# A change to a kernel

A Trainium2 kernel in Tile for eight cores. Each change is traced through the code before it is run; then its result is given, and at the end why.

## The inputs

From the reference program:

~~~python
kernel_name = 'mk_vit_tower_d1_tok_img1024_r4_f1b3a9'
~~~

The reference program's inputs, by name, type and shape, before any split over the cores:

~~~text
x: bfloat16 [32, 3, 96, 96]
L0_tok_W: bfloat16 [256, 768]
L0_tok_b: bfloat16 [256]
L0_tok_class_token: bfloat16 [1, 1, 256]
L0_tok_pos_embedding: bfloat16 [1, 37, 256]
L0_attn_ln1_w: bfloat16 [256]
L0_attn_ln1_b: bfloat16 [256]
L0_attn_q_w: bfloat16 [256, 256]
L0_attn_q_b: bfloat16 [256]
L0_attn_k_w: bfloat16 [256, 256]
L0_attn_k_b: bfloat16 [256]
L0_attn_v_w: bfloat16 [256, 256]
L0_attn_v_b: bfloat16 [256]
L0_attn_o_w: bfloat16 [256, 256]
L0_attn_o_b: bfloat16 [256]
L0_attn_ln2_w: bfloat16 [256]
L0_attn_ln2_b: bfloat16 [256]
L0_attn_fc_w: bfloat16 [1024, 256]
L0_attn_fc_b: bfloat16 [1024]
L0_attn_proj_w: bfloat16 [256, 1024]
L0_attn_proj_b: bfloat16 [256]
L0_ffn_gate_w: bfloat16 [16, 256]
L0_ffn_Wg: bfloat16 [16, 1024, 256]
L0_ffn_Wu: bfloat16 [16, 1024, 256]
L0_ffn_Wd: bfloat16 [16, 256, 1024]
L0_ffn_Sg: bfloat16 [512, 256]
L0_ffn_Su: bfloat16 [512, 256]
L0_ffn_Sd: bfloat16 [256, 512]
~~~

## The kernel

This version passes the check below.

~~~python
from concourse import mybir
import concourse.bass as bass
BF = mybir.dt.bfloat16
F32 = mybir.dt.float32
I32 = mybir.dt.int32
ALU = mybir.AluOpType
AF = mybir.ActivationFunctionType
ET = mybir.EngineType
AX = mybir.AxisListType.X
EPS = 1e-5
ALL = [list(range(8))]
LNEXP = "natural_log_exp_and_others"
GELU = "gelu_and_others"
def input_shard_spec():
    r = ("core_a", "core_b", "hbm")
    return {
        "x": (r, None, None, None),
        "L0_ffn_Wg": (r, None, None),
        "L0_ffn_Wu": (r, None, None),
        "L0_ffn_Wd": (r, None, None),
    }
def kernel(tc, ins, outs):
    nc = tc.nc
    with tc.sbuf_pool(name="sb", bufs=1) as sb, tc.psum_pool(name="ps", bufs=1) as ps:
        with tc.manual_schedule(engines={ET.PE, ET.Activation, ET.DVE}):
            body(tc, nc, sb, ps, ins, outs)
def body(tc, nc, sb, ps, ins, outs):
    V, A, G, T = nc.vector, nc.scalar, nc.gpsimd, nc.tensor
    def ap(n):
        h = ins[n]
        return h[tuple(slice(None) for _ in h.shape)]
    def t(shape, dt, name):
        return sb.tile(shape, dt, name=name)
    cnt = [0]
    cur = []
    def open_m(name, bufs):
        cm = tc.psum_pool(name=name, bufs=1)
        cur[:] = [cm, cm.__enter__(), bufs]
    def close_m():
        cur[0].__exit__(None, None, None)
    def pm(name):
        cnt[0] += 1
        return cur[1].tile([128, 512], F32, name=f"{name}{cnt[0]}", tag="m", bufs=cur[2])
    open_m("ma", 5)
    def ptw():
        cnt[0] += 1
        return ps.tile([128, 1024], BF, name=f"tw{cnt[0]}", tag="tw", bufs=1)
    def pw():
        cnt[0] += 1
        return ps.tile([128, 1024], BF, name=f"w{cnt[0]}", tag="w", bufs=2)
    def mm(out, lhsT, rhs, start, stop):
        return T.matmul(out, lhsT=lhsT, rhs=rhs, start=start, stop=stop, skip_group_check=True)
    def act(out, in_, func, **kw):
        return A.activation(out=out, in_=in_, func=func, **kw)
    A.preload_act_table_set(LNEXP)
    wz = t([128, 512], BF, "wz")
    V.memset(wz[:], 0.0)
    def warm(n, tag="tw"):
        cnt[0] += 1
        d = ps.tile([128, 512], F32, name=f"warm{cnt[0]}", tag=tag, bufs=1 if tag == "tw" else 2)
        for _ in range(n):
            mm(d[:], wz[:, 0:128], wz[:], True, True)
    def keep(z, n):
        for _ in range(n):
            mm(z[:], wz[:, 0:128], wz[:], False, False)
    idt = t([128, 128], BF, "idt")
    G.memset(idt[:], 0.0)
    G.affine_select(out=idt[:], in_=idt[:], pattern=[[-1, 128]], compare_op=ALU.not_equal, fill=1.0, base=0, channel_multiplier=1)
    Pm = t([39, 148], BF, "Pm")
    G.memset(Pm[:], 0.0)
    G.affine_select(out=Pm[:, 0:144], in_=Pm[:, 0:144], pattern=[[0, 4], [-1, 36]], compare_op=ALU.not_equal, fill=1.0, base=-1, channel_multiplier=1)
    G.affine_select(out=Pm[:, 0:144], in_=Pm[:, 0:144], pattern=[[0, 144]], compare_op=ALU.not_equal, fill=1.0, base=-37, channel_multiplier=1)
    G.affine_select(out=Pm[:, 144:148], in_=Pm[:, 144:148], pattern=[[0, 4]], compare_op=ALU.not_equal, fill=1.0, base=0, channel_multiplier=1)
    G.affine_select(out=Pm[:, 144:148], in_=Pm[:, 144:148], pattern=[[0, 4]], compare_op=ALU.not_equal, fill=1.0, base=-38, channel_multiplier=1)
    ones1 = t([1, 160], BF, "ones1")
    V.memset(ones1[:], 1.0)
    epst = t([128, 2], F32, "epst")
    V.memset(epst[:, 0:1], EPS)
    V.memset(epst[:, 1:2], EPS * EPS)
    def nat(name):
        return sb.tile([128, 4096], BF, name=name, tag=name[:3], bufs=1)
    xr = t([72, 16, 96], BF, "xr")
    nc.sync.dma_start(out=xr[:].rearrange("k p w -> k (p w)"), in_=ap("x").rearrange("b c (g p) w -> (b c g) (p w)", g=6))
    Wn = t([128, 2, 768], BF, "Wn")
    nc.sync.dma_start(out=Wn[:], in_=ap("L0_tok_W").rearrange("(h d) k -> d h k", h=2))
    ld = lambda out, in_: nc.sync.dma_start(out=out, in_=in_)
    posb = t([39, 256], BF, "posb")
    ld(posb[0:37, :], ap("L0_tok_pos_embedding")[0])
    ld(posb[37:38, :], ap("L0_tok_b").unsqueeze(0))
    ld(posb[38:39, :], ap("L0_tok_class_token")[0])
    qkvn = t([128, 3, 2, 256], BF, "qkvn")
    bqkv = t([1, 768], BF, "bqkv")
    for i, n in enumerate("qkv"):
        ld(qkvn[:, i], ap(f"L0_attn_{n}_w").rearrange("(h d) k -> d h k", h=2))
    for i, n in enumerate("qkv"):
        ld(bqkv[0:1, i * 256:i * 256 + 256], ap(f"L0_attn_{n}_b").unsqueeze(0))
    lnv = t([8, 128], BF, "lnv")
    for i, n in enumerate(["ln1_w", "ln1_b", "ln2_w", "ln2_b"]):
        ld(lnv[2 * i:2 * i + 2, :], ap("L0_attn_" + n).rearrange("(h d) -> h d", h=2))
    on = t([128, 2, 256], BF, "on")
    ld(on[:], ap("L0_attn_o_w").rearrange("(h d) k -> d h k", h=2))
    fcn = sb.tile([128, 8, 256], BF, name="fcn", tag="fcn", bufs=1)
    ld(fcn[:], ap("L0_attn_fc_w").rearrange("(c d) k -> d c k", d=128))
    pjn = sb.tile([128, 2, 1024], BF, name="pjn", tag="pjn", bufs=1)
    ld(pjn[:], ap("L0_attn_proj_w").rearrange("(h d) k -> d h k", h=2))
    ob = t([1, 256], BF, "ob")
    ld(ob[:], ap("L0_attn_o_b").unsqueeze(0))
    fcb = t([1, 1024], BF, "fcb")
    ld(fcb[:], ap("L0_attn_fc_b").unsqueeze(0))
    pjb = t([1, 256], BF, "pjb")
    ld(pjb[:], ap("L0_attn_proj_b").unsqueeze(0))
    gan = t([16, 256], BF, "gan")
    ld(gan[:], ap("L0_ffn_gate_w"))
    Wgt, Wut = nat("Wgn"), nat("Wun")
    Wgn = Wgt[:].rearrange("p (e c k) -> p e c k", e=2, c=8)
    Wun = Wut[:].rearrange("p (e c k) -> p e c k", e=2, c=8)
    Wdn = t([128, 2, 2, 1024], BF, "Wdn")
    Sgn = t([128, 4, 256], BF, "Sgn")
    Sun = t([128, 4, 256], BF, "Sun")
    Sdn = t([128, 2, 512], BF, "Sdn")
    for e in range(2):
        nc.sync.dma_start(out=Wgn[:, e], in_=ap("L0_ffn_Wg")[e].rearrange("(c d) k -> d c k", d=128))
        nc.sync.dma_start(out=Wun[:, e], in_=ap("L0_ffn_Wu")[e].rearrange("(c d) k -> d c k", d=128))
    nc.sync.dma_start(out=Sgn[:], in_=ap("L0_ffn_Sg").rearrange("(c d) k -> d c k", d=128))
    nc.sync.dma_start(out=Sun[:], in_=ap("L0_ffn_Su").rearrange("(c d) k -> d c k", d=128))
    nc.sync.dma_start(out=Sdn[:], in_=ap("L0_ffn_Sd").rearrange("(h d) k -> d h k", h=2))
    for e in range(2):
        nc.sync.dma_start(out=Wdn[:, e], in_=ap("L0_ffn_Wd")[e].rearrange("(h d) k -> d h k", h=2))
    units = []
    def evac(i, out, in_):
        if i % 2 == 0:
            V.tensor_copy(out=out, in_=in_)
        else:
            A.copy(out=out, in_=in_)
    def queue(dst, blocks):
        for k in range(0, len(blocks), 4):
            units.append((dst, k * 128, blocks[k:k + 4]))
    def pmb():
        cnt[0] += 1
        return cur[1].tile([128, 1024], BF, name=f"mw{cnt[0]}", tag="m", bufs=cur[2])
    def bg_pe(n=2, pool=pw):
        pt = pool()
        todo = [units.pop(0) for _ in range(n)]
        for j, src in enumerate(b for u in todo for b in u[2]):
            T.transpose(pt[:, j * 128:j * 128 + 128], src, idt[:])
        return pt, todo
    def bg_ev(eng, work):
        pt, todo = work
        assert all(u[0] is todo[0][0] for u in todo)
        k, n = todo[0][1], 512 * len(todo)
        evac(eng, todo[0][0][:, k:k + n], pt[:, 0:n])
    def bg(eng, n=2):
        bg_ev(eng, bg_pe(n))
    woT = t([128, 2, 256], BF, "woT")
    fcT = t([128, 8, 2, 128], BF, "fcT")
    pjT = t([128, 8, 256], BF, "pjT")
    WgT = t([128, 2, 8, 2, 128], BF, "WgT")
    WuT = t([128, 2, 8, 2, 128], BF, "WuT")
    WdT = t([128, 2, 8, 256], BF, "WdT")
    SgT = t([128, 4, 2, 128], BF, "SgT")
    SuT = t([128, 4, 2, 128], BF, "SuT")
    SdT = t([128, 4, 256], BF, "SdT")
    queue(fcT[:].rearrange("p c k n -> p (c k n)"), [fcn[:, c, kh * 128:kh * 128 + 128] for c in range(8) for kh in range(2)])
    queue(woT[:].rearrange("p k n -> p (k n)"), [on[:, dh, kh * 128:kh * 128 + 128] for kh in range(2) for dh in range(2)])
    queue(pjT[:].rearrange("p c d -> p (c d)"), [pjn[:, dh, c * 128:c * 128 + 128] for c in range(8) for dh in range(2)])
    for e in range(2):
        for dst, src in ((WgT, Wgn), (WuT, Wun)):
            queue(dst[:, e].rearrange("p c k n -> p (c k n)"), [src[:, e, c, kh * 128:kh * 128 + 128] for c in range(8) for kh in range(2)])
    queue(SgT[:].rearrange("p c k n -> p (c k n)"), [Sgn[:, c, kh * 128:kh * 128 + 128] for c in range(4) for kh in range(2)])
    queue(SuT[:].rearrange("p c k n -> p (c k n)"), [Sun[:, c, kh * 128:kh * 128 + 128] for c in range(4) for kh in range(2)])
    queue(SdT[:].rearrange("p c d -> p (c d)"), [Sdn[:, dh, c * 128:c * 128 + 128] for c in range(4) for dh in range(2)])
    for e in range(2):
        queue(WdT[:, e].rearrange("p c d -> p (c d)"), [Wdn[:, e, dh, c * 128:c * 128 + 128] for c in range(8) for dh in range(2)])
    warm(6)
    xo = t([72, 6, 16, 16], BF, "xo")
    xrv = xr[:].rearrange("k p (g q) -> k g p q", g=6)
    V.tensor_copy(out=xo[:, :, 0:8], in_=xrv[:, :, 0:8])
    A.copy(out=xo[:, 2:6, 8:16], in_=xrv[:, 2:6, 8:16])
    V.tensor_copy(out=xo[:, 0:2, 8:16], in_=xrv[:, 0:2, 8:16])
    xs = t([128, 2, 3, 148], BF, "xs")
    WT = t([128, 6, 256], BF, "WT")
    for ph in range(2):
        pt = pw()
        for g in range(6):
            T.transpose(pt[:, g * 72:g * 72 + 72], xo[:, g, 8 * ph:8 * ph + 8].rearrange("k p q -> k (p q)"), idt[0:72, 0:72])
        for c in range(3):
            evac(ph + c, xs[:, ph, c, 0:144].rearrange("p (b h g) -> p b h g", b=4, h=6),
                 pt[:, 0:432].rearrange("p (g b c h) -> p c b h g", g=6, b=4, c=3)[:, c])
    for i in range(3):
        pt = cur[1].tile([128, 1024], BF, name=f"wt{i}", tag="m", bufs=5)
        for j in range(2):
            for h in range(2):
                T.transpose(pt[:, j * 256 + h * 128:j * 256 + h * 128 + 128], Wn[:, h, (2 * i + j) * 128:(2 * i + j) * 128 + 128], idt[:])
        evac(i, WT[:, 2 * i:2 * i + 2].rearrange("p k d -> p (k d)"), pt[:, 0:512])
    wt4 = cur[1].tile([128, 1024], BF, name="wt4", tag="m", bufs=5)
    h0p = [pm("h0")[0:74, 0:256] for _ in range(2)]
    for g in range(2):
        mm(h0p[g], Pm[:, g * 74:g * 74 + 74], posb[:], True, False)
        n = 74 if g == 0 else 70
        for k in range(6):
            mm(h0p[g][0:n], xs[:, k % 2, k // 2, g * 74:g * 74 + n], WT[:, k], False, k == 5)
    wqkv = t([128, 2, 768], BF, "wqkv")
    wtl = []
    for i in range(3):
        pt = pw() if i < 2 else wt4
        wtl.append(pt)
        for kh in range(2):
            for dh in range(2):
                T.transpose(pt[:, kh * 256 + dh * 128:kh * 256 + dh * 128 + 128], qkvn[:, i, dh, kh * 128:kh * 128 + 128], idt[:])
    zA, zB = pm("zA"), pm("zB")
    pt = ptw()
    T.transpose(pt[:, 0:8], lnv[:], idt[0:8, 0:8])
    mm(zA[:], ones1[:, 0:128], bqkv[:, 0:512], True, False)
    for j in range(4):
        mm(zB[32 * j:32 * j + 32, :], ones1[:, 128:160], bqkv[:, 256:768], True, False)
    def stats(src, name):
        st = t([74, 2, 6], F32, name + "st")
        mv = t([74, 2, 2], F32, name + "mv")
        return st, mv
    def stat(src, st, mv, g):
        V.bn_stats(out=st[:, g], in_=src[g] if isinstance(src, list) else src[:, g])
        V.bn_aggr(out=mv[:, g], in_=st[:, g])
    lt = t([74, 2], F32, "lt")
    def rstd(mv, r, g, scale=1.0, bias=0):
        act(lt[:, g:g + 1], mv[:, g, 1:2], AF.Ln, scale=scale, bias=epst[0:74, bias:bias + 1])
        return act(r[:, g:g + 1], lt[:, g:g + 1], AF.Exp, scale=-0.5)
    def add_ln(x, a, b, st, mv, r):
        for g in range(2):
            V.tensor_tensor(out=x[:, g], in0=a[:, g], in1=b[g], op=ALU.add)
        for g in range(2):
            V.bn_stats(out=st[:, g], in_=x[:, g])
        for g in range(2):
            V.bn_aggr(out=mv[:, g], in_=st[:, g])
        act(lt[:], mv[:, :, 1], AF.Ln, scale=1.0, bias=epst[0:74, 0:1])
        act(r[:], lt[:], AF.Exp, scale=-0.5)
    st1, mv1 = stats(h0p, "l1")
    r1, r1x = t([74, 2], F32, "r1"), t([74, 2], F32, "r1x")
    xn = t([74, 2, 256], BF, "xn")
    h0 = t([74, 2, 256], F32, "h0")
    x1 = t([74, 2, 256], F32, "x1")
    for g in range(2):
        stat(h0p, st1, mv1, g)
        rstd(mv1, r1, g, 1.0 + EPS, 1)
    lnT = t([128, 8], F32, "lnT")
    V.tensor_copy(out=lnT[:], in_=pt[:, 0:8])
    def wq(i, eng):
        evac(eng, wqkv[:, :, i * 256:i * 256 + 256], wtl[i][:, 0:512].rearrange("p (k d) -> p k d", k=2))
    for g in range(2):
        V.tensor_scalar(out=xn[:, g], in0=h0p[g], scalar1=mv1[:, g, 0:1], scalar2=r1[:, g:g + 1], op0=ALU.subtract, op1=ALU.mult)
    wq(2, 1)
    wq(0, 1)
    wq(1, 1)
    keep(zA, 2)
    def featmajor(src, dst, wi, vonly=False):
        pt = ptw()
        for g in range(2):
            for kh in range(2):
                T.transpose(pt[:, kh * 148 + g * 74:kh * 148 + g * 74 + 74], src[:, g, kh * 128:kh * 128 + 128], idt[0:74, 0:74])
        for kh in range(2):
            s = pt[:, kh * 148:kh * 148 + 148]
            d = dst[:, kh, 0:148]
            if wi is None:
                if kh == 0:
                    V.tensor_copy(out=dst[:, :, 0:148], in_=pt[:, 0:296].rearrange("p (k n) -> p k n", k=2))
            elif kh == 0 or vonly:
                V.tensor_scalar(out=d, in0=s, scalar1=lnT[:, wi + kh:wi + kh + 1], scalar2=lnT[:, wi + 2 + kh:wi + 3 + kh], op0=ALU.mult, op1=ALU.add)
            else:
                act(d, s, AF.Identity, scale=lnT[:, wi + 1:wi + 2], bias=lnT[:, wi + 3:wi + 4])
    xnT = t([128, 2, 160], BF, "xnT")
    G.memset(xnT[:, :, 148:160], 0.0)
    featmajor(xn, xnT, 0, True)
    zV = pm("zV")
    mm(zV[:, 0:256], ones1[:, 0:128], bqkv[:, 512:768], True, False)
    for j in range(4):
        mm(zV[32 * j:32 * j + 32, 256:320], ones1[:, 128:160], bqkv[:, 64 * j:64 * j + 64], False, False)
    bg(0)
    for kh in range(2):
        mm(zA[:], xnT[:, kh, 0:128], wqkv[:, kh, 0:512], False, kh == 1)
    for kh in range(2):
        for j in range(4):
            mm(zB[32 * j:32 * j + 32, :], xnT[:, kh, 128:160], wqkv[:, kh, 256:768], False, kh == 1)
    for kh in range(2):
        mm(zV[:, 0:256], xnT[:, kh, 0:128], wqkv[:, kh, 512:768], False, kh == 1)
    for kh in range(2):
        for j in range(4):
            mm(zV[32 * j:32 * j + 32, 256:320], xnT[:, kh, 128:160], wqkv[:, kh, 64 * j:64 * j + 64], False, kh == 1)
    def phi_exp(z, n, name):
        e = t([128, n], BF, name + "e")
        act(e[:], z, AF.Exp)
        return e
    def phi_min(e):
        V.tensor_scalar(out=e[:], in0=e[:], scalar1=1.0, scalar2=None, op0=ALU.min)
    def phi(z, e, n, name):
        r = t([128, n], BF, name)
        V.scalar_tensor_tensor(out=r[:], in0=z, scalar=1.0, in1=e[:], op0=ALU.add, op1=ALU.max)
        return r
    vA = t([128, 17, 16], BF, "vA")
    vB = t([128, 17, 16], BF, "vB")
    G.memset(vA[:, 16, :], 1.0)
    G.memset(vB[:, 16, :], 1.0)
    eA = phi_exp(zA[:], 512, "qkA")
    ekB = phi_exp(zB[:, 0:256], 256, "kB")
    eqB = phi_exp(zV[:, 256:320], 64, "qB")
    A.copy(out=vA[:, 0:16, :], in_=zV[:, 0:256].rearrange("p (h e) -> p e h", h=16))
    A.copy(out=vB[:, 0:16, :], in_=zB[:, 256:512].rearrange("p (h e) -> p e h", h=16))
    bg(1)
    for g in range(2):
        A.copy(out=h0[:, g], in_=h0p[g])
    w1 = bg_pe(1)
    w2 = bg_pe(2, ptw)
    phi_min(eA)
    phi_min(ekB)
    qkA = phi(zA[:], eA, 512, "qkA")
    phi_min(eqB)
    jobs = [(qkA[:, 64 * c:64 * c + 64], qkA[:, 256:512], vA, V) for c in range(4)]
    prs, p2s, Sbs = {}, {}, {}
    def prod1(n):
        q, k, v, E = jobs[n]
        pr = sb.tile([128, 4, 16, 16], BF, name=f"pr{n}", tag="pr", bufs=5)
        E.tensor_tensor(out=pr[:], in0=q.rearrange("p (h d) -> p h d", h=4).unsqueeze(2).to_broadcast([128, 4, 16, 16]),
                        in1=k.rearrange("p (h d) -> p h d", h=16).unsqueeze(1).to_broadcast([128, 4, 16, 16]), op=ALU.mult)
        prs[n] = pr
    def sum1(n, S):
        for d in range(16):
            mm(S, idt[:], prs[n][:].rearrange("p h g d -> p (h g) d")[:, :, d], d == 0, d == 15)
        Sb = t([128, 4, 16], BF, f"Sb{n}")
        A.copy(out=Sb[:].rearrange("p h g -> p (h g)"), in_=S)
        Sbs[n] = Sb
    def prod2(n):
        q, k, v, E = jobs[n]
        p2 = sb.tile([128, 4, 17, 16], BF, name=f"p2{n}", tag="p2", bufs=5)
        E.tensor_tensor(out=p2[:], in0=Sbs[n][:].unsqueeze(2).to_broadcast([128, 4, 17, 16]),
                        in1=v[:].unsqueeze(1).to_broadcast([128, 4, 17, 16]), op=ALU.mult)
        p2s[n] = p2
    atA = t([128, 256], BF, "atA")
    atB = t([128, 64], BF, "atB")
    NDs = []
    def sum2(n):
        ND = pm("ND")
        NDs.append(ND)
        for d in range(16):
            mm(ND[:, 0:68], idt[:], p2s[n][:].rearrange("p h e g -> p (h e) g")[:, :, d], d == 0, d == 15)
    def norm(n):
        ndv = NDs[n][:, 0:68].rearrange("p (h e) -> p h e", e=17)
        rc = t([128, 4], F32, f"rc{n}")
        V.reciprocal(out=rc[:], in_=ndv[:, :, 16])
        at = atA[:, 64 * n:64 * n + 64] if n < 4 else atB[:]
        V.tensor_tensor(out=at.rearrange("p (h e) -> p h e", e=16), in0=ndv[:, :, 0:16], in1=rc[:].unsqueeze(2).to_broadcast([128, 4, 16]), op=ALU.mult)
    prod1(0)
    kB = phi(zB[:, 0:256], ekB, 256, "kB")
    qB = phi(zV[:, 256:320], eqB, 64, "qB")
    jobs.append((qB[:], kB[:], vB, G))
    prod1(4)
    sum1(0, pm("S")[:, 0:64])
    bg_ev(1, w1)
    w3 = bg_pe()
    prod1(1)
    prod1(2)
    sum1(1, pm("S")[:, 0:64])
    bg_ev(1, w3)
    prod2(0)
    prod1(3)
    sum1(2, pm("S")[:, 0:64])
    w3 = bg_pe()
    prod2(1)
    sum1(4, pm("S")[:, 0:64])
    prod2(4)
    sum1(3, pm("S")[:, 0:64])
    for g in range(2):
        rstd(mv1, r1x, g)
    for g in range(2):
        G.tensor_scalar(out=x1[:, g], in0=h0[:, g], scalar1=mv1[:, g, 0:1], scalar2=r1x[:, g:g + 1], op0=ALU.subtract, op1=ALU.mult)
    bg_ev(1, w2)
    prod2(2)
    prod2(3)
    bg_ev(0, w3)
    sum2(0)
    w4 = bg_pe()
    norm(0)
    sum2(1)
    bg_ev(1, w4)
    norm(1)
    w5 = bg_pe()
    sum2(2)
    bg_ev(0, w5)
    norm(2)
    sum2(3)
    norm(3)
    op = [pm("op")[0:74, 0:256] for _ in range(2)]
    sum2(4)
    norm(4)
    aT = t([128, 2, 148], BF, "aT")
    pt = ptw()
    for kh in range(2):
        T.transpose(pt[:, kh * 128:kh * 128 + 128], atA[:, kh * 128:kh * 128 + 128], idt[:])
    mm(op[0], ones1[:, 0:74], ob[:], True, False)
    V.tensor_copy(out=aT[:, :, 0:128], in_=pt[:, 0:256].rearrange("p (k n) -> p k n", k=2))
    ptb = pw()
    T.transpose(ptb[0:64, 0:128], atB[:], idt[:])
    T.transpose(ptb[64:128, 0:128], atB[:], idt[:])
    mm(op[1], ones1[:, 0:74], ob[:], True, False)
    for kh in range(2):
        mm(op[0], aT[:, kh, 0:74], woT[:, kh], False, kh == 1)
    bv = ptb[:, 0:128].rearrange("p (a b n) -> p a b n", a=2, b=2)
    V.tensor_copy(out=aT[0:64, :, 128:148], in_=bv[0:64, :, 0, 0:20])
    V.tensor_copy(out=aT[64:128, :, 128:148], in_=bv[64:128, :, 1, 0:20])
    x2 = t([74, 2, 256], F32, "x2")
    st2, mv2 = stats(x2, "l2")
    r2 = t([74, 2], F32, "r2")
    xn2 = t([74, 2, 256], BF, "xn2")
    for kh in range(2):
        mm(op[1], aT[:, kh, 74:148], woT[:, kh], False, kh == 1)
    works = [bg_pe(), bg_pe()]
    warm(1)
    z = [pm("z") for _ in range(3)]
    zg_ = ((0, 3), (3, 6), (6, 8))
    gaT = t([128, 2, 16], BF, "gaT")
    pt = ptw()
    for kh in range(2):
        T.transpose(pt[:, kh * 16:kh * 16 + 16], gan[:, kh * 128:kh * 128 + 128], idt[0:16, 0:16])
    for i, (c0, c1) in enumerate(zg_):
        for c in range(c0, c1):
            mm(z[i][:, (c - c0) * 148:(c - c0) * 148 + 148], fcb[:, c * 128:c * 128 + 128], ones1[:, 0:148], c == c0, False)
    add_ln(x2, x1, op, st2, mv2, r2)
    V.tensor_copy(out=gaT[:].rearrange("p k e -> p (k e)"), in_=pt[:, 0:32])
    A.preload_act_table_set(GELU)
    bg_ev(1, works[0])
    for g in range(2):
        V.tensor_scalar(out=xn2[:, g], in0=x2[:, g], scalar1=mv2[:, g, 0:1], scalar2=r2[:, g:g + 1], op0=ALU.subtract, op1=ALU.mult)
    hx = t([74, 2, 256], F32, "hx")
    G.tensor_tensor(out=hx[:], in0=h0[:], in1=x2[:], op=ALU.add)
    warm(3)
    xn2T = t([128, 2, 148], BF, "xn2T")
    featmajor(xn2, xn2T, 4, True)
    bg_ev(0, works[1])
    gT = t([128, 8, 148], BF, "gT")
    sel = t([4, 128], BF, "sel")
    G.memset(sel[:], 0.0)
    for b in (0, -2):
        G.affine_select(out=sel[:], in_=sel[:], pattern=[[-1, 2], [0, 64]], compare_op=ALU.not_equal, fill=1.0, base=b, channel_multiplier=1)
    blk = t([128, 128], BF, "blk")
    G.memset(blk[:], 0.0)
    G.memset(blk[0:64, 0:64], 1.0)
    G.memset(blk[64:128, 64:128], 1.0)
    ji = t([128, 1], I32, "ji")
    G.iota(ji[0:64], pattern=[[0, 1]], base=0, channel_multiplier=1)
    G.iota(ji[64:128], pattern=[[0, 1]], base=0, channel_multiplier=1)
    jf = t([128, 1], F32, "jf")
    V.tensor_copy(out=jf[:], in_=ji[:])
    th0 = t([128, 1], F32, "th0")
    de = t([128, 1], F32, "de")
    ti = t([128, 1], I32, "ti")
    V.tensor_scalar(out=ti[:], in0=ji[:], scalar1=24, scalar2=1 << 23, op0=ALU.logical_shift_left, op1=ALU.bitwise_or)
    V.tensor_scalar(out=th0[:], in0=ti[:].bitcast(F32), scalar1=1.0, scalar2=None, op0=ALU.mult)
    nz = t([128, 1], F32, "nz")
    V.tensor_scalar(out=nz[:], in0=jf[:], scalar1=0.5, scalar2=None, op0=ALU.is_gt)
    V.tensor_tensor(out=th0[:], in0=th0[:], in1=nz[:], op=ALU.mult)
    n1 = t([128, 1], F32, "n1")
    V.tensor_scalar(out=n1[:], in0=jf[:], scalar1=1.5, scalar2=-0.25, op0=ALU.is_gt, op1=ALU.mult)
    V.tensor_scalar(out=n1[:], in0=n1[:], scalar1=1.0, scalar2=None, op0=ALU.add)
    V.tensor_tensor(out=de[:], in0=th0[:], in1=n1[:], op=ALU.mult)
    dB = t([128, 4, 128], BF, "dB")
    V.tensor_scalar(out=dB[:, 0], in0=blk[:], scalar1=de[:], scalar2=None, op0=ALU.mult)
    W2 = t([128, 4, 2], BF, "W2")
    for i in range(1, 4):
        V.tensor_scalar(out=dB[:, i], in0=blk[:], scalar1=3.0 / 64 ** i, scalar2=None, op0=ALU.mult)
    for i in range(4):
        V.tensor_copy(out=W2[:, i], in_=dB[:, i, 0:128:64])
    cj = t([128, 4], F32, "cj")
    base = 1.0
    cfin = 1.0 - sum(3.0 / 64 ** i for i in range(1, 4))
    for i in range(1, 4):
        V.tensor_scalar(out=cj[:, i:i + 1], in0=jf[:], scalar1=3.0 / 64 ** i, scalar2=1.0 - sum(3.0 / 64 ** q for q in range(1, i)), op0=ALU.mult, op1=ALU.add)
    id4 = idt[0:4, 0:4]
    onesb = t([128, 128], BF, "onesb")
    G.memset(onesb[:], 1.0)
    tri = t([128, 128], BF, "tri")
    G.memset(tri[:], 1.0)
    G.affine_select(out=tri[:], in_=tri[:], pattern=[[1, 128]], compare_op=ALU.is_ge, fill=0.0, base=0, channel_multiplier=-1)
    ioi = t([128, 148], I32, "ioi")
    G.iota(ioi[:], pattern=[[1, 148]], base=1, channel_multiplier=0)
    iob = t([128, 148], BF, "iob")
    G.tensor_copy(out=iob[:], in_=ioi[:])
    selc = t([18, 9, 2, 64], BF, "selc")
    G.memset(selc[:], 0.0)
    G.affine_select(out=selc[:].rearrange("p c e j -> p (c e) j"), in_=selc[:].rearrange("p c e j -> p (c e) j"), pattern=[[-1, 18], [0, 64]], compare_op=ALU.not_equal, fill=1.0, base=0, channel_multiplier=1)
    selq = t([4, 2, 64], BF, "selq")
    G.memset(selq[:], 0.0)
    for b in (0, -2):
        G.affine_select(out=selq[:, :, 21], in_=selq[:, :, 21], pattern=[[-1, 2]], compare_op=ALU.not_equal, fill=1.0, base=b, channel_multiplier=1)
    is1 = t([128, 1], F32, "is1")
    G.memset(is1[0:64], 0.0)
    G.memset(is1[64:128], 1.0)
    jp = t([128, 3], F32, "jp")
    for q in range(3):
        V.tensor_scalar(out=jp[:, q:q + 1], in0=jf[:], scalar1=float(64 * q + 1), scalar2=None, op0=ALU.add)
    for i, (c0, c1) in enumerate(zg_):
        for c in range(c0, c1):
            o = z[i][:, (c - c0) * 148:(c - c0) * 148 + 148]
            for kh in range(2):
                mm(o, fcT[:, c, kh], xn2T[:, kh], False, kh == 1)
        act(gT[:, c0:c1].rearrange("p c n -> p (c n)"), z[i][:, 0:(c1 - c0) * 148], AF.Gelu)
    A.preload_act_table_set(LNEXP)
    pp = [pm("pp")[0:74, 0:256] for _ in range(2)]
    for g in range(2):
        mm(pp[g], ones1[:, 0:74], pjb[:], True, False)
    for cs in ((0, 1, 2), (3, 4, 5), (6, 7)):
        for g in range(2):
            for c in cs:
                mm(pp[g], gT[:, c, g * 74:g * 74 + 74], pjT[:, c], False, c == 7)
    works = [bg_pe(), bg_pe(), bg_pe(2, pmb)]
    h1 = t([74, 2, 256], F32, "h1")
    h1b = t([74, 2, 256], BF, "h1b")
    st3, mv3 = stats(h1, "l3")
    r3 = t([74, 2], F32, "r3")
    hn = t([74, 2, 256], BF, "hn")
    warm(1)
    add_ln(h1, hx, pp, st3, mv3, r3)
    for w_ in works[:2]:
        bg_ev(1, w_)
    wk3 = works[2]
    G.tensor_copy(out=h1b[:], in_=h1[:])
    for g in range(2):
        V.tensor_scalar(out=hn[:, g], in0=h1[:, g], scalar1=mv3[:, g, 0:1], scalar2=r3[:, g:g + 1], op0=ALU.subtract, op1=ALU.mult)
    hna = t([128, 9, 256], BF, "hna")
    with tc.collective(replica_groups=ALL, shared_outs=[hna[:]], sems=1) as cc:
        (s,) = cc.sems
        k = cc.remote_dma_broadcast_einops(hna[0:74, 0:8, :], hn[:, 0, :], remote_sem=s, repeat="R p f -> S p R f")
        k = cc.remote_dma_broadcast_einops(hna[74:128, 0:8, :], hn[0:54, 1, :], remote_sem=s, repeat="R p f -> S p R f")
        k = cc.remote_dma_broadcast_einops(hna[:, 8, :], hn[54:70, 1, :], remote_sem=s, repeat="R p f -> S (R p) f")
        cc.wait_inc(s, 48, acquire=[hna[:]])
    hnT = t([128, 2, 148], BF, "hnT")
    featmajor(hn, hnT, None, True)
    work = bg_pe()
    lg = pm("lg")[0:74, 0:32].rearrange("p (g e) -> p g e", g=2)
    for g in range(2):
        for kh in range(2):
            mm(lg[:, g], hnT[:, kh, g * 74:g * 74 + 74], gaT[:, kh], kh == 0, kh == 1)
    nmx = t([74, 2], F32, "nmx")
    V.tensor_reduce(out=nmx[:], in_=lg, axis=AX, op=ALU.max, negate=True)
    bg_ev(0, work)
    warm(4)
    ex = t([74, 2, 16], F32, "ex")
    sm = t([74, 2], F32, "sm")
    for g in range(2):
        act(ex[:, g], lg[:, g], AF.Exp, bias=nmx[:, g:g + 1], accum_out=sm[:, g:g + 1])
    bg_ev(1, wk3)
    V.reciprocal(out=sm[:], in_=sm[:])
    wt = t([74, 2, 8, 2, 2], BF, "wt")
    hi = wt[:, :, :, 0, :]
    lo_ = wt[:, :, :, 1, :]
    exv = ex[:].rearrange("p g (s e) -> p g s e", e=2)
    V.tensor_tensor(out=hi, in0=exv, in1=sm[:].unsqueeze(2).unsqueeze(3).to_broadcast([74, 2, 8, 2]), op=ALU.mult)
    for g in range(2):
        V.scalar_tensor_tensor(out=lo_[:, g], in0=exv[:, g], scalar=sm[:, g:g + 1], in1=hi[:, g], op0=ALU.mult, op1=ALU.subtract)
    bg(1)
    pt = ptw()
    for g in range(2):
        T.transpose(pt[0:32, g * 74:g * 74 + 74], wt[:, g].rearrange("p s t e -> p (s t e)"), idt[0:74, 0:74])
    wT = t([32, 148], BF, "wT")
    V.tensor_copy(out=wT[:], in_=pt[0:32, 0:148])
    key = t([4, 8, 148], BF, "key")
    with tc.collective(replica_groups=ALL, shared_outs=[key[:]], sems=1) as cc:
        (s,) = cc.sems
        cc.remote_dma_broadcast_einops(key[:], wT[:], remote_sem=s, rearrange="R (S q) n -> S q R n")
        cc.wait_inc(s, 16, acquire=[key[:]])
    bg(1)
    warm(2)
    close_m()
    open_m("mb", 1)
    La, Lb = (cur[1].tile([128, 1024], F32, name=n) for n in ("La", "Lb"))
    for i, l in enumerate((La, Lb)):
        mm(l[:, 0:512], sel[:], key[:, 4 * i:4 * i + 4, 0:128], True, True)
        mm(l[:, 512:592], sel[:], key[:, 4 * i:4 * i + 4, 128:148], True, True)
    klo = t([4, 8, 16], BF, "klo")
    G.tensor_copy(out=klo[:], in_=key[:, :, 128:144])
    kt = pm("kt")
    kv = kt[:, 0:36].rearrange("p (c q) -> p c q", q=4)
    ktb = t([128, 9, 4], BF, "ktb")
    ktf = t([128, 9, 2], F32, "ktf")
    KP = 148.0 - 592 / 2.0
    junk1 = t([128, 592], BF, "junk1")
    junk2 = t([128, 592], BF, "junk2")
    msk = t([128, 4], BF, "msk")
    lo = t([128, 1], F32, "lo")
    lo2 = t([128, 2], F32, "lo2")
    sp, sp2 = kt[:, 128:144], kt[:, 64:66]
    tcur = th0
    for it in range(4):
        cd = t([128, 1], F32, f"cd{it}")
        ca = t([128, 1], F32, f"ca{it}")
        V.tensor_scalar(out=junk1[:], in0=La[:, 0:592], scalar1=tcur[:], scalar2=KP, op0=ALU.is_ge, op1=ALU.subtract, accum_out=cd[:])
        if it == 0:
            for c in range(9):
                lhs = key[:, c, 0:128] if c < 8 else klo[:].rearrange("p r i -> p (r i)")
                mm(kv[:, c], lhs, id4, True, True)
        work = bg_pe()
        warm(2 if it in (1, 2) else 1)
        act(junk2[:], Lb[:, 0:592], AF.Sign, scale=-1.0, bias=tcur[:], accum_out=ca[:])
        if it == 0:
            A.copy(out=ktb[:], in_=kv)
            G.tensor_tensor(out=ktf[:], in0=ktb[:, :, 0:2], in1=ktb[:, :, 2:4], op=ALU.add)
        if it == 3:
            A.preload_act_table_set(GELU)
        bg_ev(1, work)
        if it == 3:
            warm(2)
        V.scalar_tensor_tensor(out=msk[:, it:it + 1], in0=ca[:], scalar=-0.5, in1=cd[:], op0=ALU.mult, op1=ALU.is_ge)
        tn = t([128, 1], F32, f"tn{it}")
        if it == 0:
            mm(sp[:, 0:1], dB[:, 0], msk[:, 0:1], True, True)
            mm(sp2, msk[:, 0:1].to_broadcast([128, 128]), W2[:, 0], True, True)
            V.tensor_copy(out=lo[:], in_=sp[:, 0:1])
            V.tensor_tensor(out=tn[:], in0=cj[:, 1:2], in1=lo[:], op=ALU.mult)
            V.tensor_copy(out=lo2[:], in_=sp2)
        elif it < 3:
            for i in range(1, it + 1):
                mm(sp[:, it:it + 1], dB[:, i], msk[:, i:i + 1], i == 1, i == it)
            V.tensor_scalar(out=tn[:], in0=sp[:, it:it + 1], scalar1=cj[:, it + 1:it + 2], scalar2=lo[:], op0=ALU.add, op1=ALU.mult)
        tcur = tn
    for i in range(1, 4):
        mm(sp[:, 10:12], msk[:, i:i + 1].to_broadcast([128, 128]), W2[:, i], i == 1, i == 3)
    warm(2)
    thr = t([128, 2], F32, "thr")
    V.scalar_tensor_tensor(out=thr[:], in0=sp[:, 10:12], scalar=cfin, in1=lo2[:], op0=ALU.add, op1=ALU.mult)
    mk = t([128, 10, 2], BF, "mk")
    G.memset(mk[:, 9], 0.0)
    V.tensor_tensor(out=mk[:, 0:9], in0=ktf[:], in1=thr[:].unsqueeze(1).to_broadcast([128, 9, 2]), op=ALU.is_ge)
    close_m()
    open_m("mc", 5)
    pin = pm("pin")
    pv = pin[:, 0:20].rearrange("p (c e) -> p c e", e=2)
    mm(pin[:, 0:20], tri[:], mk[:].rearrange("p c e -> p (c e)"), True, False)
    for s_ in range(1, 10):
        mm(pv[:, s_:10], onesb[:], mk[:, 0:10 - s_], False, s_ == 9)
    warm(2)
    pos = t([128, 18], BF, "pos")
    V.tensor_tensor(out=pos[:], in0=pin[:, 0:18], in1=mk[:, 0:9].rearrange("p c e -> p (c e)"), op=ALU.mult)
    posd = t([128, 18, 2], BF, "posd")
    V.tensor_copy(out=posd[:], in_=pos[:].unsqueeze(2).to_broadcast([128, 18, 2]))
    ncl = t([128, 2], F32, "ncl")
    pt = ptw()
    T.transpose(pt[0:18, 0:128], pos[:], idt[:])
    oh = nat("Wgn_oh")[:, 0:2664].rearrange("p (c j) -> p c j", c=18)
    def onehot(c0, c1):
        n = c1 - c0
        V.tensor_tensor(out=oh[:, c0:c1].rearrange("p c (a b) -> p c a b", b=2),
                        in0=iob[:].rearrange("p (a b) -> p a b", b=2).unsqueeze(1).to_broadcast([128, n, 74, 2]),
                        in1=posd[:, c0:c1].unsqueeze(2).to_broadcast([128, n, 74, 2]), op=ALU.is_equal)
    onehot(0, 4)
    posT = t([18, 128], BF, "posT")
    A.copy(out=posT[:], in_=pt[0:18, 0:128])
    A.copy(out=ncl[:], in_=pin[:, 18:20])
    for c0, c1 in ((4, 8), (8, 13), (13, 18)):
        onehot(c0, c1)
    ga = [pm("ga"), pm("ga")]
    def gather(kh, c):
        mm(ga[kh][:, 0:296], hna[:, c, kh * 128:kh * 128 + 128], oh[:, 2 * c:2 * c + 2].rearrange("p e j -> p (e j)"), c == 0, c == 8)
    for c0, c1 in ((0, 2), (2, 4), (4, 6), (6, 9)):
        for kh in range(2):
            for c in range(c0, c1):
                gather(kh, c)
    pra, prb, prc = [ps.tile([128, 512], F32, name="pr" + k, tag=g_, bufs=n_) for k, g_, n_ in (("a", "tw", 1), ("b", "w", 2), ("c", "w", 2))]
    posr = t([128, 1184], BF, "posr")
    def posrow(o, c0, c1):
        for c in range(c0, c1):
            mm(o[:, (c - c0) * 128:(c - c0) * 128 + 128], selc[:, c].rearrange("p e j -> p (e j)"), posT[:], True, True)
    nt = t([128, 1], F32, "nt")
    G.tensor_tensor(out=nt[:], in0=ncl[:, 1:2], in1=ncl[:, 0:1], op=ALU.subtract)
    G.tensor_tensor(out=nt[:], in0=nt[:], in1=is1[:], op=ALU.mult)
    G.tensor_tensor(out=nt[:], in0=nt[:], in1=ncl[:, 0:1], op=ALU.add)
    G.tensor_scalar(out=nt[:], in0=nt[:], scalar1=-1.0, scalar2=148.0, op0=ALU.mult, op1=ALU.add)
    ohT = nat("Wun_ohT")[:, 0:3552].rearrange("p (q n) -> p q n", q=3)
    xg = t([128, 2, 2, 150], BF, "xg")
    G.memset(xg[:, :, :, 148], 0.0)
    for e in range(2):
        G.tensor_copy(out=xg[:, :, e, 149], in_=hnT[:, :, 144])
    posrow(pra, 0, 4)
    V.tensor_copy(out=xg[:, 0, :, 0:148], in_=ga[0][:, 0:296].rearrange("p (e j) -> p e j", e=2))
    A.copy(out=xg[:, 1, :, 0:148], in_=ga[1][:, 0:296].rearrange("p (e j) -> p e j", e=2))
    hT = t([128, 2, 8, 192], BF, "hT")
    def side_pe(i):
        if i == 0:
            posrow(prb, 4, 8)
            posrow(prc, 8, 9)
        if i == 1:
            for e in range(2):
                for c in range(9):
                    mm(wsp[:, 2 * e:2 * e + 2], oh[:, 2 * c + e, 0:128], ktb[:, c, e:4:2], c == 0 and e == 0, c == 8)
    def side_ev(i):
        if i == 0:
            A.copy(out=posr[:, 0:512], in_=pra[:])
            V.tensor_copy(out=posr[:, 1024:1152], in_=prc[:, 0:128])
            V.tensor_scalar(out=posr[:, 1152:1184], in0=iob[:, 0:32], scalar1=nt[:], scalar2=150.0, op0=ALU.is_le, op1=ALU.mult)
        if i == 1:
            A.copy(out=posr[:, 512:1024], in_=prb[:])
        if 2 <= i < 5:
            V.tensor_scalar(out=ohT[:, i - 2], in0=posr[:], scalar1=jp[:, i - 2:i - 1], scalar2=None, op0=ALU.is_equal)
    G.memset(hT[:, :, :, 150:192], 0.0)
    for e in range(2):
        for c0, c1 in ((0, 3), (3, 6), (6, 8)):
            n = (c1 - c0) * 150
            zg, zu = pm("zg"), pm("zu")
            for z, w in ((zg, WgT), (zu, WuT)):
                for c in range(c0, c1):
                    for kh in range(2):
                        mm(z[:, (c - c0) * 150:(c - c0) * 150 + 150], w[:, e, c, kh], xg[:, kh, e], kh == 0, kh == 1)
            i = e * 3 + c0 // 3
            if i == 1:
                wsp = ps.tile([128, 512], F32, name="wsp", tag="tw", bufs=1)
            side_pe(i)
            gl = sb.tile([128, 450], BF, name=f"gl{e}{c0}", tag="gl", bufs=3)
            act(gl[:, 0:n], zg[:, 0:n], AF.Gelu)
            V.tensor_tensor(out=hT[:, e, c0:c1, 0:150], in0=gl[:, 0:n].rearrange("p (c n) -> p c n", n=150), in1=zu[:, 0:n].rearrange("p (c n) -> p c n", n=150), op=ALU.mult)
            side_ev(i)
    for e in range(2):
        mm(wsp[64 * e:64 * e + 64, 4:5], selq[:, e], key[:, 0, 144:145], False, False)
        mm(wsp[64 * e:64 * e + 64, 5:6], onesb[0:1, 0:64], idt[0:1, 1:2], False, False)
        for c in range(9):
            mm(wsp[64 * e:64 * e + 20, 4:6], oh[:, 2 * c + e, 128:148], ktb[:, c, e:4:2], False, c == 8)
    ws = t([128, 6], F32, "ws")
    V.tensor_copy(out=ws[:], in_=wsp[:, 0:6])
    wsel = t([128, 3], F32, "wsel")
    for e in range(2):
        for q in range(2):
            V.tensor_tensor(out=wsel[64 * e:64 * e + 64, q:q + 1], in0=ws[64 * q:64 * q + 64, 2 * e:2 * e + 1], in1=ws[64 * q:64 * q + 64, 2 * e + 1:2 * e + 2], op=ALU.add)
    V.tensor_tensor(out=wsel[:, 2:3], in0=ws[:, 4:5], in1=ws[:, 5:6], op=ALU.add)
    eo = t([128, 3, 256], BF, "eo")
    for q, (j0, m) in enumerate(((0, 64), (64, 64), (128, 64))):
        eop = pm("eop")
        for c in range(8):
            for e in range(2):
                mm(eop[64 * e:64 * e + m, 0:256], hT[:, e, c, j0:j0 + m], WdT[:, e, c], c == 0, c == 7)
        V.tensor_scalar(out=eo[:, q], in0=eop[:, 0:256], scalar1=wsel[:, q:q + 1], scalar2=None, op0=ALU.mult)
    hsT = t([128, 4, 148], BF, "hsT")
    def shared(c0):
        zg, zu = pm("sg"), pm("su")
        for z, w in ((zg, SgT), (zu, SuT)):
            for c in range(c0, c0 + 2):
                for kh in range(2):
                    mm(z[:, (c - c0) * 148:(c - c0) * 148 + 148], w[:, c, kh], hnT[:, kh], kh == 0, kh == 1)
        gs = sb.tile([128, 450], BF, name=f"gs{c0}", tag="gl", bufs=3)
        act(gs[:, 0:296], zg[:, 0:296], AF.Gelu)
        V.tensor_tensor(out=hsT[:, c0:c0 + 2].rearrange("p c n -> p (c n)"), in0=gs[:, 0:296], in1=zu[:, 0:296], op=ALU.mult)
    shared(0)
    part = t([128, 2, 8, 128], BF, "part")
    partB = t([128, 256], BF, "partB")
    partC = t([32, 256], BF, "partC")
    for h in range(2):
        for c in (0, 4):
            sc = pm("sc")
            for b in range(4):
                for q in range(3):
                    mm(sc[:, b * 128:b * 128 + 128], ohT[:, q, (c + b) * 128:(c + b) * 128 + 128], eo[:, q, 128 * h:128 * h + 128], q == 0, q == 2)
            evac(c // 4, part[:, h, c:c + 4].rearrange("p c d -> p (c d)"), sc[:])
    sc = pm("sc")
    for q in range(3):
        mm(sc[:, 0:256], ohT[:, q, 1024:1152], eo[:, q], q == 0, q == 2)
    mm(sc[0:32, 256:512], ohT[:, 2, 1152:1184], eo[:, 2], True, True)
    V.tensor_copy(out=partB[:], in_=sc[:, 0:256])
    A.copy(out=partC[:], in_=sc[0:32, 256:512])
    shared(2)
    RA = [t([128, 8, 128], BF, f"RA{h}") for h in range(2)]
    RB = t([128, 256], BF, "RB")
    RC = t([32, 256], BF, "RC")
    OH = [sb.tile([128, 8, 256], BF, name=f"OA{h}", tag=("fcn", "pjn")[h], bufs=1) for h in range(2)]
    OB = t([20, 8, 256], BF, "OB")
    with tc.collective(replica_groups=ALL, shared_outs=[RA[0][:], RA[1][:], RB[:], RC[:], OH[0][:], OH[1][:], OB[:]], sems=6) as cc:
        s, s3, s2, *so = cc.sems
        cc.remote_dma_broadcast_einops(RA[0][:], part[:, 0], remote_sem=s, rearrange="R p S f -> S p R f")
        cc.remote_dma_broadcast_einops(RA[1][:], part[:, 1], remote_sem=s3, rearrange="R p S f -> S p R f")
        cc.remote_dma_broadcast_einops(RB[:], partB[:], remote_sem=s2, rearrange="R (S p) f -> S (R p) f")
        cc.remote_dma_broadcast_einops(RC[:], partC[:], remote_sem=s2, rearrange="R (S p) f -> S (R p) f")
        cc.wait_inc(s, 16, acquire=[RA[0][:]])
        cc.wait_inc(s3, 16, acquire=[RA[1][:]])
        cc.wait_inc(s2, 32, acquire=[RB[:], RC[:]])
        assert not units, len(units)
        sBw = t([128, 8, 20], BF, "sBw")
        sCw = t([32, 8, 20], BF, "sCw")
        G.memset(sBw[:], 0.0)
        G.memset(sCw[:], 0.0)
        G.affine_select(out=sBw[:], in_=sBw[:], pattern=[[-16, 8], [-1, 20]], compare_op=ALU.not_equal, fill=1.0, base=0, channel_multiplier=1)
        G.affine_select(out=sCw[:], in_=sCw[:], pattern=[[-4, 8], [-1, 20]], compare_op=ALU.not_equal, fill=1.0, base=16, channel_multiplier=1)
        G.memset(sBw[:, :, 16:20], 0.0)
        G.memset(sCw[:, :, 0:16], 0.0)
        sB = t([128, 20], BF, "sB")
        sC = t([32, 20], BF, "sC")
        for dst, src in ((sB, sBw), (sC, sCw)):
            G.tensor_tensor(out=src[:, 0:4], in0=src[:, 0:4], in1=src[:, 4:8], op=ALU.add)
            G.tensor_tensor(out=src[:, 0:2], in0=src[:, 0:2], in1=src[:, 2:4], op=ALU.add)
            G.tensor_tensor(out=dst[:], in0=src[:, 0], in1=src[:, 1], op=ALU.add)
        shf = t([74, 128], BF, "shf")
        G.memset(shf[:], 0.0)
        G.affine_select(out=shf[:], in_=shf[:], pattern=[[-1, 128]], compare_op=ALU.not_equal, fill=1.0, base=74, channel_multiplier=1)
        fpA = [pm(f"fpA{h}")[:, 0:128] for h in range(2)]
        fpB = pm("fpB")[0:20, 0:256]
        def base(h):
            d = slice(128 * h, 128 * h + 128)
            mm(fpA[h], idt[0:74, :], h1b[:, 0, d], True, False)
            mm(fpA[h], shf[:], h1b[:, 1, d], False, False)
            for c in range(2):
                mm(fpA[h], hsT[:, c, 0:128], SdT[:, c, d], False, False)
        FA = [t([128, 128], BF, f"FA{h}") for h in range(2)]
        FB = t([20, 256], BF, "FB")
        base(0)
        for h in range(2):
            for r in range(8):
                mm(fpA[h], idt[:], RA[h][:, r], False, False)
            for c in range(2, 4):
                mm(fpA[h], hsT[:, c, 0:128], SdT[:, c, 128 * h:128 * h + 128], False, c == 3)
            evac(h, FA[h][:], fpA[h])
            if h == 0:
                base(1)
        mm(fpB, idt[0:74, 54:74], h1b[:, 1], True, False)
        for c in range(4):
            mm(fpB, hsT[:, c, 128:148], SdT[:, c], False, False)
        mm(fpB, sB[:], RB[:], False, False)
        mm(fpB, sC[:], RC[:], False, True)
        V.tensor_copy(out=FB[:], in_=fpB)
        for h in range(2):
            for k in range(2):
                cc.remote_dma_broadcast_einops(OH[k][64 * k:64 * k + 64, :, 128 * h:128 * h + 128], FA[h][64 * k:64 * k + 64], remote_sem=so[k], repeat="R p f -> S p R f")
        cc.remote_dma_broadcast_einops(OB[:], FB[:], remote_sem=so[2], repeat="R p f -> S p R f")
        cc.wait_inc(so[0], 32, acquire=[OH[0][:]])
        cc.wait_inc(so[1], 32, acquire=[OH[1][:]])
        cc.wait_inc(so[2], 16, acquire=[OB[:]])
    o = outs[0][:, :, :].rearrange("(r b) n d -> b n r d", b=4)
    nc.sync.dma_start(out=o[0, 1:37], in_=OH[0][0:36])
    A.dma_start(out=o[1, 1:29], in_=OH[0][36:64])
    nc.sync.dma_start(out=o[1, 29:37], in_=OH[1][64:72])
    A.dma_start(out=o[2, 1:37], in_=OH[1][72:108])
    nc.sync.dma_start(out=o[3, 1:21], in_=OH[1][108:128])
    A.dma_start(out=o[3, 21:37], in_=OB[0:16])
    nc.sync.dma_start(out=o[:, 0], in_=OB[16:20])
    close_m()
~~~

## The check

Each version is built for the chip and then run in the instruction-level simulator with its race detector on. The run must end, and the outputs must be finite and agree with the reference within bounds. A version can fail by a data race, a semaphore race, a deadlock, NaN or inf, wrong values, a read of memory that it has not written, or a refusal by the build. The simulator fills memory that was never written with NaN and refuses most reads of bytes that still belong to an earlier tile. Tile gives a tile its slot at its first write; tiles of one tag take their slots in the order in which the code first writes them, while other ready work may be reordered; a deadlock over slots is found when the kernel is built.

## Change 1, to the kernel above

~~~diff
--- before.py
+++ after.py
@@ -481,13 +481,14 @@
     G.iota(ioi[:], pattern=[[1, 148]], base=1, channel_multiplier=0)
     iob = t([128, 148], BF, "iob")
     G.tensor_copy(out=iob[:], in_=ioi[:])
-    selc = t([18, 9, 2, 64], BF, "selc")
-    G.memset(selc[:], 0.0)
-    G.affine_select(out=selc[:].rearrange("p c e j -> p (c e) j"), in_=selc[:].rearrange("p c e j -> p (c e) j"), pattern=[[-1, 18], [0, 64]], compare_op=ALU.not_equal, fill=1.0, base=0, channel_multiplier=1)
     selq = t([4, 2, 64], BF, "selq")
     G.memset(selq[:], 0.0)
     for b in (0, -2):
         G.affine_select(out=selq[:, :, 21], in_=selq[:, :, 21], pattern=[[-1, 2]], compare_op=ALU.not_equal, fill=1.0, base=b, channel_multiplier=1)
+    m20 = t([128, 1], F32, "m20")
+    G.memset(m20[:], 0.0)
+    G.memset(m20[0:20], 1.0)
+    G.memset(m20[64:84], 1.0)
     is1 = t([128, 1], F32, "is1")
     G.memset(is1[0:64], 0.0)
     G.memset(is1[64:128], 1.0)
@@ -634,14 +635,16 @@
     for s_ in range(1, 10):
         mm(pv[:, s_:10], onesb[:], mk[:, 0:10 - s_], False, s_ == 9)
     warm(2)
-    pos = t([128, 18], BF, "pos")
-    V.tensor_tensor(out=pos[:], in0=pin[:, 0:18], in1=mk[:, 0:9].rearrange("p c e -> p (c e)"), op=ALU.mult)
+    pos = t([128, 2, 9], BF, "pos")
+    V.tensor_tensor(out=pos[:].rearrange("p e c -> p c e"), in0=pv[:, 0:9], in1=mk[:, 0:9], op=ALU.mult)
     posd = t([128, 18, 2], BF, "posd")
-    V.tensor_copy(out=posd[:], in_=pos[:].unsqueeze(2).to_broadcast([128, 18, 2]))
+    V.tensor_copy(out=posd[:].rearrange("p (c e) d -> p c e d", e=2), in_=pos[:].rearrange("p e c -> p c e").unsqueeze(3).to_broadcast([128, 9, 2, 2]))
     ncl = t([128, 2], F32, "ncl")
     pt = ptw()
-    T.transpose(pt[0:18, 0:128], pos[:], idt[:])
-    oh = nat("Wgn_oh")[:, 0:2664].rearrange("p (c j) -> p c j", c=18)
+    T.transpose(pt[0:18, 0:128], pos[:].rearrange("p e c -> p (e c)"), idt[:])
+    ohn = nat("Wgn_oh")
+    G.memset(ohn[:, 2664:2712], 0.0)
+    oh = ohn[:, 0:2664].rearrange("p (c j) -> p c j", c=18)
     def onehot(c0, c1):
         n = c1 - c0
         V.tensor_tensor(out=oh[:, c0:c1].rearrange("p c (a b) -> p c a b", b=2),
@@ -660,11 +663,11 @@
         for kh in range(2):
             for c in range(c0, c1):
                 gather(kh, c)
-    pra, prb, prc = [ps.tile([128, 512], F32, name="pr" + k, tag=g_, bufs=n_) for k, g_, n_ in (("a", "tw", 1), ("b", "w", 2), ("c", "w", 2))]
     posr = t([128, 1184], BF, "posr")
-    def posrow(o, c0, c1):
-        for c in range(c0, c1):
-            mm(o[:, (c - c0) * 128:(c - c0) * 128 + 128], selc[:, c].rearrange("p e j -> p (e j)"), posT[:], True, True)
+    pdr = tc.dram_tile([18, 128], BF, name="pdr")
+    nc.sync.dma_start(out=pdr[:], in_=posT[:])
+    for e in range(2):
+        (nc.sync, nc.scalar)[e].dma_start(out=posr[64 * e:64 * e + 64, 0:1152], in_=pdr[9 * e:9 * e + 9].rearrange("c n -> (c n)").unsqueeze(0).to_broadcast([64, 1152]))
     nt = t([128, 1], F32, "nt")
     G.tensor_tensor(out=nt[:], in0=ncl[:, 1:2], in1=ncl[:, 0:1], op=ALU.subtract)
     G.tensor_tensor(out=nt[:], in0=nt[:], in1=is1[:], op=ALU.mult)
@@ -675,25 +678,16 @@
     G.memset(xg[:, :, :, 148], 0.0)
     for e in range(2):
         G.tensor_copy(out=xg[:, :, e, 149], in_=hnT[:, :, 144])
-    posrow(pra, 0, 4)
+    wsp = ps.tile([128, 512], F32, name="wsp", tag="tw", bufs=1)
+    for e in range(2):
+        for c in range(9):
+            mm(wsp[:, 2 * e:2 * e + 2], oh[:, 2 * c + e, 0:128], ktb[:, c, e:4:2], c == 0 and e == 0, c == 8)
     V.tensor_copy(out=xg[:, 0, :, 0:148], in_=ga[0][:, 0:296].rearrange("p (e j) -> p e j", e=2))
     A.copy(out=xg[:, 1, :, 0:148], in_=ga[1][:, 0:296].rearrange("p (e j) -> p e j", e=2))
     hT = t([128, 2, 8, 192], BF, "hT")
-    def side_pe(i):
-        if i == 0:
-            posrow(prb, 4, 8)
-            posrow(prc, 8, 9)
+    def side_ev(i):
         if i == 1:
-            for e in range(2):
-                for c in range(9):
-                    mm(wsp[:, 2 * e:2 * e + 2], oh[:, 2 * c + e, 0:128], ktb[:, c, e:4:2], c == 0 and e == 0, c == 8)
-    def side_ev(i):
-        if i == 0:
-            A.copy(out=posr[:, 0:512], in_=pra[:])
-            V.tensor_copy(out=posr[:, 1024:1152], in_=prc[:, 0:128])
             V.tensor_scalar(out=posr[:, 1152:1184], in0=iob[:, 0:32], scalar1=nt[:], scalar2=150.0, op0=ALU.is_le, op1=ALU.mult)
-        if i == 1:
-            A.copy(out=posr[:, 512:1024], in_=prb[:])
         if 2 <= i < 5:
             V.tensor_scalar(out=ohT[:, i - 2], in0=posr[:], scalar1=jp[:, i - 2:i - 1], scalar2=None, op0=ALU.is_equal)
     G.memset(hT[:, :, :, 150:192], 0.0)
@@ -706,25 +700,27 @@
                     for kh in range(2):
                         mm(z[:, (c - c0) * 150:(c - c0) * 150 + 150], w[:, e, c, kh], xg[:, kh, e], kh == 0, kh == 1)
             i = e * 3 + c0 // 3
-            if i == 1:
-                wsp = ps.tile([128, 512], F32, name="wsp", tag="tw", bufs=1)
-            side_pe(i)
             gl = sb.tile([128, 450], BF, name=f"gl{e}{c0}", tag="gl", bufs=3)
             act(gl[:, 0:n], zg[:, 0:n], AF.Gelu)
             V.tensor_tensor(out=hT[:, e, c0:c1, 0:150], in0=gl[:, 0:n].rearrange("p (c n) -> p c n", n=150), in1=zu[:, 0:n].rearrange("p (c n) -> p c n", n=150), op=ALU.mult)
             side_ev(i)
-    for e in range(2):
-        mm(wsp[64 * e:64 * e + 64, 4:5], selq[:, e], key[:, 0, 144:145], False, False)
-        mm(wsp[64 * e:64 * e + 64, 5:6], onesb[0:1, 0:64], idt[0:1, 1:2], False, False)
-        for c in range(9):
-            mm(wsp[64 * e:64 * e + 20, 4:6], oh[:, 2 * c + e, 128:148], ktb[:, c, e:4:2], False, c == 8)
-    ws = t([128, 6], F32, "ws")
-    V.tensor_copy(out=ws[:], in_=wsp[:, 0:6])
+    for c in range(9):
+        for e in range(2):
+            x_ = 2 * c * 148 + 128 + 84 * e
+            mm(wsp[:, 4 + 2 * e:6 + 2 * e], ohn[:, x_:x_ + 128], ktb[:, c, e:4:2], False, c == 8)
+    mm(wsp[:, 8:9], selq[:].rearrange("p e j -> p (e j)"), key[:, 0, 144:145], False, True)
+    ws = t([128, 9], F32, "ws")
+    V.tensor_copy(out=ws[:], in_=wsp[:, 0:9])
     wsel = t([128, 3], F32, "wsel")
-    for e in range(2):
+    wt2 = t([128, 1], F32, "wt2")
+    for e in range(2):
+        h_ = slice(64 * e, 64 * e + 64)
         for q in range(2):
-            V.tensor_tensor(out=wsel[64 * e:64 * e + 64, q:q + 1], in0=ws[64 * q:64 * q + 64, 2 * e:2 * e + 1], in1=ws[64 * q:64 * q + 64, 2 * e + 1:2 * e + 2], op=ALU.add)
-    V.tensor_tensor(out=wsel[:, 2:3], in0=ws[:, 4:5], in1=ws[:, 5:6], op=ALU.add)
+            V.tensor_tensor(out=wsel[h_, q:q + 1], in0=ws[64 * q:64 * q + 64, 2 * e:2 * e + 1], in1=ws[64 * q:64 * q + 64, 2 * e + 1:2 * e + 2], op=ALU.add)
+    for e in range(2):
+        h_ = slice(64 * e, 64 * e + 64)
+        V.tensor_tensor(out=wt2[h_], in0=ws[h_, 4 + 2 * e:5 + 2 * e], in1=ws[h_, 5 + 2 * e:6 + 2 * e], op=ALU.add)
+    V.scalar_tensor_tensor(out=wsel[:, 2:3], in0=wt2[:], scalar=m20[:], in1=ws[:, 8:9], op0=ALU.mult, op1=ALU.add)
     eo = t([128, 3, 256], BF, "eo")
     for q, (j0, m) in enumerate(((0, 64), (64, 64), (128, 64))):
         eop = pm("eop")
~~~

### Trace

1. Hunks in order.
 - Constants: `selc` goes; `m20` [128,1] F32 is added by three Pool memsets.
 - `pos` becomes [128,2,9] (e before c); `posd` and the transpose input follow. `ohn` names the whole "Wgn_oh" tile, and Pool zeroes columns 2664:2712.
 - PSUM tiles `pra`, `prb`, `prc` (tags "tw", "w") and `posrow` go. `posT` is stored to DRAM tile `pdr`, and two DMAs (SP, ACT) broadcast it into `posr[:, 0:1152]`.
 - `wsp` (tag "tw") opens before the FFN loop, with its first 18 matmuls; `side_pe` goes and `side_ev` shrinks.
 - The tail fills `wsp` columns 4:9 over 128 partitions; `ws` becomes 9 wide, with `wt2` and a masked add.

2. Is any removed name still read? `selc` was read only in `posrow`. `posrow` was called only at the `pra` line and in `side_pe`, all removed. `prb` and `prc` were read only in the removed `side_ev` copies. Nothing dangles.

3. Does the new `pos` order agree with its readers? `out=pos[:].rearrange("p e c -> p c e")` walks [128,9,2], matching `pv[:, 0:9]` and `mk[:, 0:9]`; only one input is in PSUM. `posd` entry 2c+e takes pos[e,c]: entry 0 is (c0,e0), 9 is (c4,e1), 17 is (c8,e1). That is the order `onehot` and `gather` expect. The transposed input is contiguous, so `posT` row is 9e+c.

4. Does `posr` receive the same content? Formerly partition 64e+j, column 128c+i held row 2c+e of the old `posT`. Now `pdr[9 * e:9 * e + 9]` flattened gives row 9e+c at columns 128c..128c+127. For e=0, c=0 it is row 0; e=0, c=4 row 4; e=1, c=8 row 17 at columns 1024:1152. Both give pos[i,e,c]. 9·128 = 1152 matches the destination width, and e=1 starts at partition 64. Everything is BF, so no cast is needed from SP or ACT. The source repeats, the destination names each element once.

5. Can the loads overtake the store? The Trainium skill's DMA page says that two DMAs are not ordered by sharing a queue, so completion must be awaited. `pdr` is a tile, so the read after write through it is an ordinary tracked dependency, and Tile emits the wait on both SP and ACT. The later `V.tensor_scalar` into `ohT` reads all of `posr` and so depends on both loads and on the column 1152:1184 write.

6. Can ACT hang at its DMA? ACT's order is the copy to `posT`, the copy to `ncl`, then the e=1 load, then the `xg` copy. The load waits on the SP store, which waits on the `posT` copy already ahead of it. That copy waits on the PE transpose, ahead of every matmul needing `xg`. No arrow points back; the cost is only a stall.

7. Is `posr[:, 1152:1184]` in time? `side_ev` trips are i = 0,1,2,3,4,5. At i=1 DVE writes those columns from `nt`; `ohT` writes come at i=2,3,4. The move from i=0 to i=1 still precedes the first reader.

8. Is the "tw" slot free for `wsp`? With bufs=1 its predecessor is `pt` of the position transpose, whose sole reader is ACT's copy to `posT`. PE waits for that copy before the first `wsp` matmul. No `warm` or `ptw` follows, so `wsp` keeps the bank to the end. Its early matmuls read `oh`, finished by `onehot(13, 18)` ahead, and `ktb` from the search.

9. Do the accumulate bits fit? The first matmul, c=0 and e=0, has start True over 128 partitions. The Trainium skill's PSUM page says this clears the whole 2 KiB bank in the written quadrants. Columns 2:4, 4:6, 6:8 and 8:9 therefore begin by overwriting, and the first three then add. All nine columns get all 128 partitions, so `ws` reads nothing unwritten; dropping the old zero-valued `onesb` matmul leaves no gap.

10. Are the sliding weight windows right and in written bytes? x_ = 296c + 128 + 84e.
 - c=0, e=0: 128..255; partitions 0..19 are block 0 columns 128..147.
 - c=0, e=1: 212..339; block 1 column 128 is at 276, partition 64, so 64..83 hold columns 128..147.
 - c=4, e=1: 1396..1523; block 9 starts at 1332, column 128 at 1460, again partition 64.
 - c=8, e=1: 2580..2707; the one-hots end at 2664 and the memset reaches 2711.

 The rest is finite 0/1 data.

11. Does masking discard that rest? `wt2` takes columns 4,5 for partitions 0..63 and 6,7 for 64..127. `m20` is one on 0..19 and 64..83, zero elsewhere, with finite operands. Column 8 is nonzero only at partitions 21 and 85, where `selq` adds key rows e and e+2. The sum equals the former value: tail weights at 0..19 and the class-token weight at 21.

12. Does the Pool memset endanger the reused "Wgn" slot? Consumed units before it: 15 by `w5`, 19 after the first `works`, 25 after the second. The last Wgn unit is index 20, so its transposes are issued before this code. The memset becomes the first write and must wait for that release. The one-hot writes belong to the same tile and inherit the release; their columns 0:2664 are disjoint from 2664:2712. The last window's matmul tracks the memset.

13. Legality and names: Pool touches SBUF only; DVE inputs start on matching partitions. SBUF name "wt2" also occurs as a PSUM tile in pool "ma", but the pools differ. Removing `selc` frees more than is added.

14. Weighing: no step leaves a fault. The riskiest new access is the `posr` load through DRAM, closed by the tracked `pdr` dependency; next is the final window, closed by `G.memset(ohn[:, 2664:2712], 0.0)`. Residual doubt rests on the builder's handling of `tc.dram_tile`. A pass is forecast.

Verdict before the run: it passes the check (chance of passing: 83 in 100).

### Result

The version passed the check.

## Why change 1 passed

A near version read memory that it had not written, or went out of bounds:

~~~text
concourse.bass_interp.WorkerFailure: Worker process crashed during simulation: 1 (exit code 1), 2 (exit code 1), 3 (exit code 1), 4 (exit code 1), 5 (exit code 1), 6 (exit code 1), 7 (exit code 1), 8 (exit code 1)
Worker 1 raised RuntimeError: Attempt to read data for sbuf tensor Wgn_oh_1146 (id: 151) accessed memory that's potentially conflicting with
- Wgn_167 (line 81, id: 24)
(The other workers' errors are in this exception's `raised`, and on stderr.)
~~~

From that version to this one:

~~~diff
--- before.py
+++ after.py
@@ -644,4 +644,5 @@
     T.transpose(pt[0:18, 0:128], pos[:].rearrange("p e c -> p (e c)"), idt[:])
     ohn = nat("Wgn_oh")
+    G.memset(ohn[:, 2664:2712], 0.0)
     oh = ohn[:, 0:2664].rearrange("p (c j) -> p c j", c=18)
     def onehot(c0, c1):
~~~

The easiest place to break was the sliding window `ohn[:, x_:x_ + 128]`. Its starts are `2 * c * 148 + 128 + 84 * e`, so the last trip, c=8 and e=1, reads columns 2580 to 2707. The one-hot comparisons write only columns 0 to 2663 of the tile, so 44 columns, 2664 to 2707, lie past them. `nat("Wgn_oh")` takes tag "Wgn" with one buffer, whose earlier occupant is the weight tile `Wgn`. `G.memset(ohn[:, 2664:2712], 0.0)` gives those columns to the new tile and sets them to zero.

The near version differs by that line alone. Its message reports a read of `Wgn_oh` that conflicts with `Wgn`. It names no instruction; the reader is likely that last window's matmul, since every other window ends at or below column 2623.

The deciding rule comes from the check's statement and the message: most reads of bytes still belonging to an earlier tile are refused, and this one was. Masking by `m20` does not excuse the read. The values themselves also hold: `posr` gets row 9e+c for column block c, and `wsp` columns 4 to 8 begin by overwriting after the single start flag. What the near version would yield on a chip is not run.

The trace in hindsight. The forecast was right. Step 10 decided it: it put the last window at 2580..2707 against one-hots ending at 2664 and a memset reaching 2711, which recounts exactly. Step 12 recounts too: 15, 19 and 25 units consumed, with the last `Wgn` unit at index 20, so the slot's release precedes the memset. Step 14 ranked this window second, behind the `pdr` round trip, yet named the very line whose absence fails. The pass settles, for the build and simulator, step 14's doubt about `tc.dram_tile` and the step 5 dependency of both loads on the store, which rested on unprinted Tile tracking.

To carry over. When a matmul window slides past the data written in a tile that reuses another tile's slot, compute the last window's end and check that every column up to it is written under the new tile's name, even where a mask later discards the result.
